# A change to a kernel

A Trainium2 kernel in raw Bass. Each change is traced through the code before it is run; then its result is given, and at the end why.

## The inputs

From the reference program:

~~~python
kernel_name = 'mk_perceiver_d1_seqx_r2_0ea943'
~~~

The reference program's inputs, by name, type and shape:

~~~text
x: float32 [2, 512, 512]
ctx_2048: float32 [2, 8192, 1024]
mask_BxS2_if0: int32 [2, 8192]
L0_xattn_W_in: float32 [512, 512]
L0_xattn_b_in: float32 [512]
L0_xattn_g_res: float32 [512]
L0_xattn_g_init: float32 [1024]
L0_attn_w_qkv: float32 [512, 1536]
L0_attn_b_qkv: float32 [1536]
L0_attn_w_out: float32 [512, 512]
L0_attn_b_out: float32 [512]
L0_ffn_Wg: float32 [512, 8]
L0_ffn_W1: float32 [8, 512, 1024]
L0_ffn_b1: float32 [8, 1024]
L0_ffn_W2: float32 [8, 1024, 512]
L0_ffn_b2: float32 [8, 512]
~~~

## The kernel

This version passes the check below. Parts that the changes do not touch are left out, as marked.

~~~python
import math
from contextlib import ExitStack
import concourse.bass as bass
from concourse import mybir
F32 = mybir.dt.float32
F32R = mybir.dt.float32r
BF16 = mybir.dt.bfloat16
I32 = mybir.dt.int32
U32 = mybir.dt.uint32
ALU = mybir.AluOpType
ACT = mybir.ActivationFunctionType
AX = mybir.AxisListType
P = 128
B, L, D = 2, 512, 512
T = B * L
NT = T // P
LT = L // P
DC = D // P
DG = 1024
NLEN = 8192
NJ = NLEN // P
HEADS, HD = D // 32, 32
WIN, STRIDE = 256, 128
NWIN = 2
AROWS = STRIDE * (NWIN - 1) + WIN
AT = AROWS // P
LAST_OF_WINDOW = [7, 8, 15, 16]
ORDER = [b * (L // P) + i for b in range(B) for i in range(AROWS // P)] + \
        [b * (L // P) + i for b in range(B) for i in range(AROWS // P, L // P)]
E, H = 8, 1024
HC = H // P
# ... lines 32 to 38 stand in the diff
FULL_TILES = 2 * T // P
LATE = SLOT_TILES - FULL_TILES
TC = SLOT_TILES + 1
WQ = 4
WCOLS = DC * H + HC * D
QCOLS = WCOLS // WQ
def perceiver_layer(nc, x_in, ctx_in, lens_in, w_in, b_in, g_res, g_init, w_qkv, b_qkv, w_out, b_out,
                    w_gate, w1, b1, w2, b2, out):
    x_rows = x_in.rearrange("b (i p) d -> p (b i) d", p=P)
    with ExitStack() as ctx:
        def sem(name):
            return ctx.enter_context(nc.semaphore(name))
# ... lines 51 to 53 left out
        banks = [t[:] for t in banks_lo] + [head_banks[:, h, :] for h in range(4)] + [t[:] for t in banks_hi]
        BASE = 16512
        K = 1024
        def place(name, shape, dtype, at):
            return nc.alloc_sbuf_tensor_at(name, shape, dtype, offset=BASE + at)
        x_res = place("x_res", [P, NT, D], F32, 0)
        SMALL, RAW, MID, BIG = 16 * K, 27 * K, 43 * K, 79 * K
# ... lines 61 to 71 left out
        before = small("before", [P, P], F32)
# ... lines 73 to 75 left out
        lnb = small("lnb", [P, 1], F32)
        iota16 = small("iota16", [P, 16], F32)
# ... lines 78 to 80 left out
        bn = small("bn", [P, NT, 6], F32)
        mv = small("mv", [P, NT, 2], F32)
        var_eps = small("var_eps", [P, NT], F32)
        sd = small("sd", [P, NT], F32)
        minus_half = small("minus_half", [P, NT], F32)
        rstd = small("rstd", [P, NT], F32)
        row_scale = small("row_scale", [P, NT], F32)
        row_shift = small("row_shift", [P, NT], F32)
        tmp8 = small("tmp8", [P, NT], F32)
        ctx_ss = small("ctx_ss", [P, NT], F32)
        ctx_rs = small("ctx_rs", [P, NT], F32)
        exp_first = small("exp_first", [P, 1], F32)
        prefix = small("prefix", [P, B], F32)
        ctx_sb = place("ctx_sb", [P, B * LT, DG], F32, BIG)
        patches = place("patches", [P, B * LT, D], F32, BIG + 32 * K)
        decay = place("decay", [P, B * LT, L], F32, BIG + 48 * K)
        w_in_sb = place("w_in_sb", [P, DC, D], F32, BIG + 64 * K)
        w_inT_hi = place("w_inT_hi", [P, DC, D], F32R, BIG + 72 * K)
        w_inT_lo = [place(f"w_inT_lo{k}", [P, D], F32R, at) for k, at in
                    enumerate((RAW + 12 * K, RAW + 14 * K, MID + 12 * K, MID + 14 * K))]
        hnT_hi = place("hnT_hi", [P, 2, DC, P], F32R, BIG + 80 * K)
        hnT_lo = place("hnT_lo", [P, 2, DC, P], F32R, BIG + 64 * K)
        hn = place("hn", [P, 2, D], F32, BIG + 84 * K)
        oh_hi = place("oh_hi", [P, B * NJ, 16], BF16, BIG + 88 * K)
        oh_lo = place("oh_lo", [P, B * NJ, 32], BF16, BIG + 92 * K)
        lens_f = place("lens_f", [P, B * NJ], F32, BIG + 100 * K)
        within = place("within", [P, B, NJ], F32, BIG + 100 * K + 512)
        bidx = place("bidx", [P, B * NJ], F32, BIG + 101 * K)
        wrap = place("wrap", [P, B * NJ], F32, BIG + 101 * K + 512)
# ... lines 110 to 118 stand in the diff
        squares = place("squares", [P, DG], F32, BIG + 119 * K)
        lens_i = place("lens_i", [P, B, NJ], I32, BIG + 123 * K + 512)
        hits = place("hits", [16, B, 32], F32, BIG + 124 * K)
        w_raw = place("w_raw", [P, 2, QCOLS], F32, RAW)
        wq_raw = [place(f"wq_raw{k}", [P, 3 * D], F32, at) for k, at in
                  enumerate((RAW, RAW + 6 * K, MID + 24 * K, MID + 30 * K))]
        b_v_row = small("b_v_row", [P, D], F32)
        b_out_row = small("b_out_row", [P, D], F32)
# ... lines 127 to 130 left out
        wq_hi = place("wq_hi", [P, DC, 3 * D], F32R, BIG)
        wq_lo = place("wq_lo", [P, DC, 3 * D], F32R, BIG + 88 * K)
        xn = place("xn", [P, 2, D], F32, BIG + 24 * K)
# ... lines 134 to 221 left out
        b2_row = place("b2_row", [P, 2, D], F32, MID + 24 * K)
        y_sb = place("y_sb", [P, 2, D], F32, MID + 28 * K)
        y_late = place("y_late", [P, LATE, D], F32, 0)
        w_hi = place("w_hi", [P, 2 * WCOLS], F32R, BIG)
        w_lo = place("w_lo", [P, 2 * WCOLS], F32R, BIG + 64 * K)
        x3_dram = nc.dram_tensor("x3_rows", (T + P, D), F32, kind="Internal").ap()
        out_rows = out.rearrange("b l d -> (b l) d")
        x_loaded, h_used = [sem(f"x_loaded{i}") for i in range(NT)], sem("h_used")
        lens_loaded, ctx_loaded = sem("lens_loaded"), [sem("ctx_loaded0"), sem("ctx_loaded1")]
        w_in_loaded, rows_loaded, g_res_loaded = sem("w_in_loaded"), sem("rows_loaded"), sem("g_res_loaded")
        consts, consts2 = sem("consts"), sem("consts2")
        vector_step, pool_step = sem("vector_step"), sem("pool_step")
        lens_scanned, prefix_done, onehots, hits_done, blocks_ready, rows_counted = (
            sem(n) for n in ("lens_scanned", "prefix_done", "onehots", "hits_done", "blocks_ready", "rows_counted"))
# ... lines 236 to 241 stand in the diff
        h_turned, hnT_hi_ready, hnT_lo_ready, embedded, x1_ready = (
            sem(n) for n in ("h_turned", "hnT_hi_ready", "hnT_lo_ready", "embedded", "x1_ready"))
        w_inT_hi_ready, ctx_scale = sem("w_inT_hi_ready"), sem("ctx_scale")
# ... lines 245 to 247 left out
        att_var, att_scale, xn_ready, xn_turned, xnT_hi_ready = (
            sem(n) for n in ("att_var", "att_scale", "xn_ready", "xn_turned", "xnT_hi_ready"))
# ... lines 250 to 257 left out
        projected, cols_loaded = sem("projected"), sem("cols_loaded")
# ... lines 259 to 281 left out
        class Steps:
            def __init__(self, eng, done):
                self.eng, self.done, self.count = eng, done, 0
            def step(self, ins):
                ins.then_inc(self.done, 1)
                self.count += 1
            def join(self):
                self.eng.wait_ge(self.done, self.count)
            def then(self, ins):
                self.step(ins)
                self.join()
        def unit_bank(b, u):
            return (0, 1, 6)[((2 * DC + AT) * b + u) % 3]
# ... lines 295 to 304 left out
        def _(sp):
            def w_quarter(e, q):
                if q < 2:
                    return w1[bass.ds(e, 1), q * 2 * P:(q + 1) * 2 * P, :].rearrange("a (k p) n -> p (a k) n", p=P)
                return w2[bass.ds(e, 1), (q - 2) * 4 * P:(q - 1) * 4 * P, :].rearrange("a (k p) n -> p (a k) n", p=P)
            def load_quarter(e, q):
# ... lines 311 to 319 stand in the diff
                if b == 0:
                    sp.dma_start(g_init_row[:], g_init[0:D].partition_broadcast(P)).then_inc(rows_loaded, 16)
                    sp.dma_start(b_in_row[:], b_in.partition_broadcast(P)).then_inc(rows_loaded, 16)
# ... lines 323 to 325 left out
            sp.dma_start(b_v_row[:], b_qkv[2 * D:3 * D].partition_broadcast(P)).then_inc(cols_loaded, 16)
            sp.dma_start(b_out_row[:], b_out.partition_broadcast(P)).then_inc(cols_loaded, 16)
            sp.dma_start(b_qk_col[:], b_qkv[0:2 * D].rearrange("(k p) -> p k", p=P),
                         allow_slow_non_contiguous=True).then_inc(cols_loaded, 16)
# ... lines 330 to 333 left out
            for i in range(NT):
                sp.wait_ge(x2_ready, i + 1)
                sp.dma_start(out_rows[i * P:(i + 1) * P, :], x_res[:, i, :]).then_inc(x2_stored, 16)
                sp.wait_ge(x3_ready, i + 1)
                sp.dma_start(x3_dram[i * P:(i + 1) * P, :], x3[:, i % 2, :]).then_inc(x3_stored[i % 2], 16)
                if i == 0:
                    sp.dma_start(x3_dram[T:T + P, :], x_res[:, 0, :]).then_inc(x2_stored, 16)
# ... lines 341 to 363 left out
            def load_next_expert(t):
# ... lines 365 to 375 left out
                with sp.Else():
                    for q in range(2):
                        sp.sem_inc(raw_loaded[q], 32)
# ... lines 379 to 411 left out
        def _(pool):
            pool.memset(ident[:], 0.0).then_inc(consts, 1)
            pool.memset(before[:], 1.0).then_inc(consts, 1)
            pool.memset(ones_bf[:], 1.0).then_inc(consts, 1)
            pool.memset(lnb[:], LOGP).then_inc(consts, 1)
            pool.memset(ones_f[:], 1.0).then_inc(consts, 1)
            pool.memset(diag16[:], 0.0).then_inc(consts, 1)
            pool.wait_ge(consts, 6)
            pool.affine_select(out=ident[:], in_=ident[:], compare_op=ALU.not_equal, fill=1.0, base=0,
                               pattern=[[-1, P]], channel_multiplier=1).then_inc(consts2, 1)
            pool.affine_select(out=before[:], in_=before[:], compare_op=ALU.is_gt, fill=0.0, base=0,
                               pattern=[[1, P]], channel_multiplier=-1).then_inc(consts2, 1)
            pool.affine_select(out=diag16[:], in_=diag16[:], compare_op=ALU.not_equal, fill=1.0, base=0,
                               pattern=[[-1, 16]], channel_multiplier=1).then_inc(consts2, 1)
            exact = dict(allow_small_or_imprecise_dtypes=True)
            pool.iota(s_col[:], [[P, LT]], base=0, channel_multiplier=1, **exact).then_inc(consts2, 1)
            pool.iota(iota16[:], [[1, 16]], base=0, channel_multiplier=0, **exact).then_inc(consts2, 1)
            pool.iota(iota32[:], [[1, 32]], base=0, channel_multiplier=0, **exact).then_inc(consts2, 1)
            roots = Steps(pool, pool_step)
            def scale_rows(i, var, scale):
                pool.wait_ge(var[0], var[1])
                roots.then(pool.tensor_scalar(tmp8[:, i:i + 1], mv[:, i, 1:2], LN_EPS, None, ALU.add))
                roots.then(pool.tensor_tensor(rstd[:, i:i + 1], tmp8[:, i:i + 1], minus_half[:, 0:1], ALU.pow))
                pool.tensor_scalar(row_shift[:, i:i + 1], mv[:, i, 0:1], rstd[:, i:i + 1], -1.0, ALU.mult,
                                   ALU.mult).then_inc(scale, 1)
# ... lines 437 to 447 stand in the diff
                roots.then(pool.tensor_scalar(ctx_rs[:, cols], ctx_ss[:, cols], 1.0 / DG, RMS_EPS, ALU.mult, ALU.add))
                pool.tensor_tensor(ctx_rs[:, cols], ctx_rs[:, cols], minus_half[:, 0:LT], ALU.pow).then_inc(ctx_scale, 1)
            def add_b_in(n):
# ... lines 451 to 475 stand in the diff
                                   in1=oT_hi[:, out_slot(n), :].bitcast(F32), op=ALU.subtract).then_inc(oT_lo_ready, 1)
            for i in range(NT):
                scale_rows(i, (x3_var, i + 1), x3_scale)
# ... lines 479 to 499 left out
            def add_rows(t, r, first=False):
# ... lines 501 to 506 left out
                pool.indirect_dma_start(out=out_rows, out_offset=bass.IndirectOffsetOnAxis(ap=add_at[r][:].bitcast(U32), axis=0),
                                        in_=y_sb[:, r, :], in_offset=None, bounds_check=T - 1, oob_is_err=False,
                                        compute_op=ALU.add).then_inc(y_stored[r], 16)
# ... lines 510 to 534 left out
            def late_add(k):
# ... lines 536 to 543 left out
                pool.indirect_dma_start(out=out_rows, out_offset=bass.IndirectOffsetOnAxis(ap=slot_token[:, t:t + 1].bitcast(U32), axis=0),
                                        in_=y_late[:, k, :], in_offset=None, bounds_check=T - 1, oob_is_err=False,
                                        compute_op=ALU.add).then_inc(late_stored[k], 16)
# ... lines 547 to 569 left out
                    ending(t)
                pool.nop(nofuse=True)
            late_tiles(FULL_TILES)
# ... lines 573 to 603 stand in the diff
                act.activation(wq_hi[:, k, :], wq_raw[k][:], ACT.Copy).then_inc(wq_hi_ready, 1)
            def keep_hnT_hi(n):
                act.wait_ge(h_turned, n + 1)
                if n >= 2:
                    act.wait_ge(h_used, n - 1)
                act.activation(hnT_hi[:, n % 2].rearrange("p k t -> p (k t)"), banks[3 + n % 2],
                               ACT.Copy).then_inc(hnT_hi_ready, 1)
            def keep_plug(b):
                act.wait_ge(scanned, b + 1)
                act.activation(plug[:, b, :], plug[:, b, :], ACT.Relu).then_inc(plug_ready, 1)
            def mark_late(n):
                b, k = divmod(ORDER[n], LT)
                act.wait_ge(plug_ready, b + 1)
                if n >= 2:
                    act.wait_ge(decay_ready, n - 1)
                act.activation(gap[:, n % 2, k * P:], plug[:, b, k * P:], ACT.Relu, bias=s_far[:, k:k + 1],
                               scale=-FAR).then_inc(marked, 1)
            def exp_gap_of(n):
                k = ORDER[n] % LT
# ... lines 623 to 690 stand in the diff
                    act.wait_ge(xn_turned, m - 1)
                if m == 0:
# ... lines 693 to 703 stand in the diff
                c = is_k * DC + g
                act.wait_ge(qk_summed, 2 * DC * b + u + 1)
                act.activation((qT, kT)[is_k][:, g, b * AROWS:(b + 1) * AROWS], banks[unit_bank(b, u)][:, 0:AROWS],
                               ACT.Identity, bias=b_qk_col[:, c:c + 1]).then_inc(qk_ready, 1)
            def keep_max(b):
                act.wait_ge(max_turned, b + 1)
                act.activation(maxT[:, b, :], banks[7][:, 0:WIN], ACT.Copy).then_inc(maxT_ready, 1)
            for u in range(2 * DC):
                keep_qk(0, u)
                if u < DC:
                    act.wait_ge(w_out_loaded, 16)
                    act.activation(w_out_hi[u][:], w_out_sb[:, u, :], ACT.Copy).then_inc(w_out_hi_ready, 1)
# ... lines 716 to 719 left out
            def exponents(n):
# ... lines 721 to 723 left out
                act.activation(probsT[:, n % 2].rearrange("p h a q -> p h (a q)"), head_banks[:], ACT.Exp,
                               scale=HD ** -0.5).then_inc(exp_done, 1)
# ... lines 726 to 729 left out
            def split_hi(base, q, n):
                act.wait_ge(raw_loaded[q % 2], 16 * (2 * n + q // 2) + 16)
                act.activation(w_hi[:, bass.ds(base + q * QCOLS, QCOLS)], w_raw[:, q % 2, :], ACT.Copy).then_inc(hi_split, 1)
            for i in range(NT):
# ... lines 734 to 737 left out
                act.activation(x3[:, i % 2, :], x_res[:, i, :], ACT.Identity, bias=row_shift[:, i:i + 1],
                               scale=rstd[:, i:i + 1]).then_inc(x3_ready, 1)
# ... lines 740 to 742 left out
            act.activation(exp_gap[:], exp_gap[:], ACT.Exp).then_inc(gap2_exp, 1)
            def take_x(t, r):
                act.wait_ge(xg_turned, t + 1)
                act.activation(xT_hi[:].rearrange("p k t -> p (k t)"), banks[5], ACT.Copy).then_inc(xT_hi_ready, 1)
# ... lines 747 to 752 left out
            def give_late(t):
# ... lines 754 to 756 left out
                act.activation(y_late[:, k, :], y_late[:, k, :], ACT.Copy, scale=slot_score[:, t:t + 1]).then_inc(y_scaled, 1)
            def give_y(t, r):
# ... lines 759 to 762 left out
                act.activation(y_sb[:, r, :], y_sb[:, r, :], ACT.Copy, scale=score_col[:, r:r + 1]).then_inc(y_scaled, 1)
            def tile(t, r, first=False, last=False):
# ... lines 765 to 785 left out
                with act.Else():
                    act.sem_inc(hi_split, WQ)
# ... lines 788 to 807 left out
        def _(dve):
            own = Steps(dve, vector_step)
            dve.wait_ge(consts, 6)
            dve.wait_ge(lens_loaded, 16)
            own.then(dve.tensor_copy(lens_f[:], lens_i[:].rearrange("p b j -> p (b j)")))
# ... lines 813 to 846 stand in the diff
                dve.scalar_tensor_tensor(w_inT_lo[k][:], banks[(1, 2, 5, 6)[k]], g_res_col[:, k:k + 1],
                                         w_inT_hi[:, k, :].bitcast(F32), ALU.mult, ALU.subtract).then_inc(w_in_ready, 1)
            def keep_hnT_lo(n):
                dve.wait_ge(hnT_hi_ready, n + 1)
                if n >= 2:
                    dve.wait_ge(h_used, n - 1)
                dve.tensor_tensor(hnT_lo[:, n % 2].rearrange("p k t -> p (k t)"), banks[3 + n % 2],
                                  hnT_hi[:, n % 2].rearrange("p k t -> p (k t)").bitcast(F32),
                                  ALU.subtract).then_inc(hnT_lo_ready, 1)
            def onehot_lo(b):
                dve.tensor_tensor(oh_lo[:, b * NJ:(b + 1) * NJ, :],
                                  cell_lo[:, b * NJ:(b + 1) * NJ].unsqueeze(2).to_broadcast([P, NJ, 32]),
                                  iota32[:].unsqueeze(1).to_broadcast([P, NJ, 32]), ALU.is_equal).then_inc(onehots, 1)
            def block_rows(b):
                dve.wait_ge(hits_done, b + 1)
                own.then(dve.tensor_scalar(hits[:, b, :], banks[1 + b][0:16, 0:32], 1.0, None, ALU.min))
                dve.tensor_tensor(blocks[:, b], hits[:, b, :].unsqueeze(1).to_broadcast([16, 16, 32]),
                                  diag16[:].unsqueeze(2).to_broadcast([16, 16, 32]), ALU.mult).then_inc(blocks_ready, 1)
            def scan_plug(b):
                dve.wait_ge(rows_counted, b + 1)
                dve.tensor_tensor_scan(plug[:, b, :], ones_f[:], banks[1 + b], -1.0, ALU.mult, ALU.add).then_inc(scanned, 1)
            def measure_gap(n):
                b, k = divmod(ORDER[n], LT)
                dve.wait_ge(marked, n + 1)
                dve.scalar_tensor_tensor(gap[:, n % 2, k * P:], plug[:, b, k * P:], s_col[:, k:k + 1],
                                         gap[:, n % 2, k * P:], ALU.subtract, ALU.add).then_inc(gap_ready, 1)
            def add_embed(n):
# ... lines 874 to 880 stand in the diff
                own.then(dve.bn_stats(bn[:, i, :], x_res[:, i, :]))
                dve.bn_aggr(mv[:, i, :], bn[:, i, :]).then_inc(att_var, 1)
            def keep_xnT_lo(m):
                dve.wait_ge(xnT_hi_ready, m + 1)
                dve.tensor_tensor(xnT_lo[:, :, m * P:(m + 1) * P], banks[3 + m % 2].rearrange("p (k t) -> p k t", k=DC),
                                  xnT_hi[:, :, m * P:(m + 1) * P].bitcast(F32), ALU.subtract).then_inc(xnT_lo_ready, 1)
            def split_wq_lo(k):
                dve.wait_ge(wq_hi_ready, k + 1)
# ... lines 889 to 946 stand in the diff
            own.then(dve.tensor_copy(slot_col_f[:], slot_col[:, 0:1]))
            dve.wait_ge(qk_summed, 1)
            own.step(dve.memset(max_row[:].rearrange("p b q h s x -> p (b q h s x)"), 0.0))
            own.step(dve.memset(ones_sum[:], 1.0))
            dve.tensor_scalar(slot_ones[:], iota16[:, 0:8].unsqueeze(2).to_broadcast([P, 8, P]), slot_col_f[:, 0:1], None,
                              ALU.is_equal).then_inc(slot_ones_ready, 1)
            own.join()
            dve.wait_ge(cols_loaded, 48)
            def keep_v(b, i):
                m = b * AT + i
                dve.wait_ge(v_summed, m + 1)
                dve.tensor_tensor(v_sb[:, m, :], banks[unit_bank(b, 2 * DC + i)], b_v_row[:], ALU.add).then_inc(v_ready, 1)
# ... lines 959 to 986 left out
            def keep_heads(n):
# ... lines 988 to 991 left out
                dve.tensor_tensor(o_f[:, n % 2, :], banks[n % 2][:, 0:WIN], sum_inv[:, n % 2, :],
                                  ALU.mult).then_inc(o_ready, 1)
# ... lines 994 to 1125 left out
            def take_y(t, r, first=False):
                dve.wait_ge(down_done, t + 1)
                dve.wait_ge(b2_loaded[r], 16 * (t // 2) + 16)
                if isinstance(t, int) and t >= FULL_TILES:
                    dve.wait_ge(x2_stored, 16 * (NT + 1))
                    dve.tensor_tensor(y_late[:, t - FULL_TILES, :], banks[4], b2_row[:, r, :], ALU.add).then_inc(y_added, 1)
# ... lines 1132 to 1134 left out
                dve.tensor_tensor(y_sb[:, r, :], banks[4], b2_row[:, r, :], ALU.add).then_inc(y_added, 1)
            def tile(t, r, first=False, last=False, begin=False):
# ... lines 1137 to 1158 left out
                with dve.Else():
                    dve.sem_inc(lo_split, WQ)
# ... lines 1161 to 1180 left out
            late_tiles(FULL_TILES)
        @block.tensor
        def _(pe):
# ... lines 1184 to 1191 stand in the diff
            def turn_h(n):
                pe.wait_ge(normed, n + 1)
                if n >= 2:
                    pe.wait_ge(hnT_lo_ready, n - 1)
                for k in range(DC):
                    last = pe.transpose(banks[3 + n % 2][:, k * P:(k + 1) * P], hn[:, n % 2, k * P:(k + 1) * P], ident[:])
# ... lines 1198 to 1218 stand in the diff
                pe.wait_ge(xn_ready, m + 1)
                if m >= 2:
                    pe.wait_ge(xnT_lo_ready, m - 1)
                else:
                    pe.wait_ge(hnT_lo_ready, NT - 1 + m)
                for k in range(DC):
# ... lines 1225 to 1231 stand in the diff
                                     start=(j == 0), stop=(j == NJ - 1))
                last.then_inc(hits_done, 1)
            def spread_rows(b):
# ... lines 1235 to 1272 stand in the diff
            pe.wait_ge(wq_lo_ready, DC)
            pe.wait_ge(xnT_lo_ready, B * AT)
            pe.wait_ge(x1_ready, NT - 1)
            part_pairs = ((wq_hi, xnT_hi), (wq_hi, xnT_lo), (wq_lo, xnT_hi))
            def free_unit_bank(b, u):
                if u >= 3:
                    if u - 3 < 2 * DC:
                        pe.wait_ge(qk_ready, 2 * DC * b + u - 2)
                    else:
                        pe.wait_ge(v_ready, AT * b + u - 2 - 2 * DC)
                elif b > 0:
                    pe.wait_ge(v_ready, AT * (b - 1) + u + AT - 2)
            def project_qk(b, u):
# ... lines 1286 to 1288 left out
                for k in range(DC):
                    for n, (w, xt) in enumerate(part_pairs):
# ... lines 1291 to 1524 left out
~~~

## The check

Each version is built for the chip and then run in the instruction-level simulator with its race detector on. The run must end, and the outputs must be finite and agree with the reference within bounds. A version can fail by a data race, a semaphore race, a deadlock, NaN or inf, wrong values, a read of memory that it has not written, or a refusal by the build. The simulator fills memory that was never written with NaN and refuses most reads of bytes that still belong to an earlier tile.

## Change 1, to the kernel above

~~~diff
--- before.py
+++ after.py
@@ -32,7 +32,9 @@
 LN_EPS = 1e-5
 RMS_EPS = 1e-5
 FAR = 1000.0
-EMBED_BANKS = (5, 6, 0, 7)
+EMBED_BANKS = (5, 6, 0, 7, 1, 2, 5, 7)
+ROOT_SETS = ((0, 1, 2), (4, 5, 6, 3, 7))
+SET_COLS = (slice(0, 3), slice(3, NT))
 LOGP = -0.001
 DT = -math.log(-math.expm1(LOGP))
 SLOT_TILES = 2 * T // P + E - 1
@@ -110,9 +112,9 @@
         cell = place("cell", [P, B * NJ], I32, BIG + 102 * K)
         cell_hi = place("cell_hi", [P, B * NJ], I32, BIG + 102 * K + 512)
         cell_lo = place("cell_lo", [P, B * NJ], I32, BIG + 123 * K)
-        plug = place("plug", [P, B, L], F32, BIG + 103 * K)
-        ones_f = place("ones_f", [P, L], F32, BIG + 107 * K)
-        gap = place("gap", [P, 2, L], F32, BIG + 109 * K)
+        gap = place("gap", [P, 2, L], F32, BIG + 103 * K)
+        plug = place("plug", [P, B, L], F32, BIG + 107 * K)
+        ones_f = place("ones_f", [P, L], F32, BIG + 111 * K)
         blocks = place("blocks", [16, B, 16, 32], BF16, BIG + 113 * K)
         b_in_row = place("b_in_row", [P, D], F32, BIG + 126 * K)
         g_init_row = place("g_init_row", [P, D], F32, BIG + 117 * K)
@@ -236,6 +238,7 @@
         ctx_summed, ctx_gained, patches_ready = sem("ctx_summed"), sem("ctx_gained"), sem("patches_ready")
         var_ready, rooted, scales_ready, normed, xb_ready = (
             sem(n) for n in ("var_ready", "rooted", "scales_ready", "normed", "xb_ready"))
+        cells_ready, rows_hot = sem("cells_ready"), sem("rows_hot")
         scanned, plug_ready, marked = sem("scanned"), sem("plug_ready"), sem("marked")
         gap_ready, decay_ready = sem("gap_ready"), sem("decay_ready")
         w_in_turned, w_in_ready = sem("w_in_turned"), sem("w_in_ready")
@@ -311,9 +314,11 @@
                 n = H if q < 2 else D
                 sp.dma_start(w_raw[:, q % 2, :].rearrange("p (k n) -> p k n", n=n),
                              w_quarter(e, q)).then_inc(raw_loaded[q % 2], 16)
-            for i in range(0, NT, 2):
+            for i in (0, 2):
                 sp.dma_start(x_res[:, i, :], x_rows[:, i, :]).then_inc(x_loaded[i], 16)
             sp.dma_start(w_in_sb[:], w_in.rearrange("(j p) d -> p j d", p=P)).then_inc(w_in_loaded, 16)
+            for i in ROOT_SETS[1]:
+                sp.dma_start(x_res[:, i, :], x_rows[:, i, :]).then_inc(x_loaded[i], 16)
             for b in range(B):
                 sp.dma_start(ctx_sb[:, b * LT:(b + 1) * LT, :],
                              ctx_in[b, 0:L, :].rearrange("(k p) d -> p k d", p=P)).then_inc(ctx_loaded[b], 16)
@@ -437,11 +442,10 @@
             roots.step(pool.memset(minus_half[:], -0.5))
             pool.wait_ge(consts2, 6)
             pool.tensor_scalar(s_far[:], s_col[:], FAR, None, ALU.mult).then_inc(consts2, 1)
-            def gain_ctx(b):
-                pool.wait_ge(ctx_loaded[b], 16)
-                for i in range(b * LT, (b + 1) * LT):
-                    pool.tensor_tensor(out=patches[:, i, :], in0=ctx_sb[:, i, 0:D], in1=g_init_row[:],
-                                       op=ALU.mult).then_inc(ctx_gained, 1)
+            def gain_ctx(i):
+                pool.wait_ge(ctx_loaded[i // LT], 16)
+                pool.tensor_tensor(out=patches[:, i, :], in0=ctx_sb[:, i, 0:D], in1=g_init_row[:],
+                                   op=ALU.mult).then_inc(ctx_gained, 1)
             def root_ctx(b):
                 cols = slice(b * LT, (b + 1) * LT)
                 pool.wait_ge(ctx_summed, (b + 1) * LT)
@@ -451,25 +455,50 @@
                 i = ORDER[n]
                 pool.wait_ge(normed, n + 1)
                 pool.tensor_tensor(out=x_res[:, i, :], in0=x_res[:, i, :], in1=b_in_row[:], op=ALU.add).then_inc(xb_ready, 1)
-            pool.wait_ge(rows_loaded, 32)
-            gain_ctx(0)
-            root_ctx(0)
-            add_b_in(0)
-            gain_ctx(1)
-            add_b_in(1)
-            root_ctx(1)
-            for n in range(2, NT):
-                add_b_in(n)
-            pool.wait_ge(cols_loaded, 48)
-            scale_rows(ORDER[0], (att_var, 1), att_scale)
-            for n, i in enumerate(ORDER):
-                if n + 1 < B * AT:
-                    scale_rows(ORDER[n + 1], (att_var, n + 2), att_scale)
+            def add_b_out(n):
+                i = ORDER[n]
                 pool.wait_ge(x1_ready, n + 1)
                 if n < B * AT:
                     pool.wait_ge(xn_ready, n + 1)
                 pool.tensor_tensor(out=x_res[:, i, :], in0=x_res[:, i, :], in1=b_out_row[:],
                                    op=ALU.add).then_inc(xo_ready, 1)
+            def scale_xn(n):
+                scale_rows(ORDER[n], (att_var, n + 1), att_scale)
+            pool.wait_ge(cells_ready, 1)
+            pool.tensor_tensor(out=oh_hi[:], in0=cell_hi[:].unsqueeze(2).to_broadcast([P, B * NJ, 16]),
+                               in1=iota16[:].unsqueeze(1).to_broadcast([P, B * NJ, 16]), op=ALU.is_equal
+                               ).then_inc(rows_hot, 1)
+            pool.wait_ge(rows_loaded, 32)
+            gain_ctx(0)
+            add_b_in(0)
+            gain_ctx(1)
+            root_ctx(0)
+            gain_ctx(2)
+            gain_ctx(3)
+            add_b_in(1)
+            gain_ctx(4)
+            gain_ctx(5)
+            add_b_in(2)
+            add_b_in(3)
+            gain_ctx(6)
+            gain_ctx(7)
+            root_ctx(1)
+            add_b_in(4)
+            scale_xn(0)
+            add_b_in(5)
+            add_b_in(6)
+            scale_xn(1)
+            pool.wait_ge(cols_loaded, 48)
+            add_b_out(0)
+            scale_xn(2)
+            add_b_out(1)
+            scale_xn(3)
+            scale_xn(4)
+            add_b_out(2)
+            add_b_in(7)
+            scale_xn(5)
+            for n in range(3, NT):
+                add_b_out(n)
             for n in range(B * NWIN * DC):
                 pool.wait_ge(oT_hi_ready, n + 1)
                 pool.tensor_tensor(out=oT_lo[:, out_slot(n), :], in0=o_f[:, n % 2, :],
@@ -573,31 +602,35 @@
         @block.scalar
         def _(act):
             act.dma_start(lens_i[:], lens_in.rearrange("b (p j) -> p b j", p=P)).then_inc(lens_loaded, 16)
-            for i in range(1, NT, 2):
-                act.dma_start(x_res[:, i, :], x_rows[:, i, :]).then_inc(x_loaded[i], 16)
+            act.dma_start(x_res[:, 1, :], x_rows[:, 1, :]).then_inc(x_loaded[1], 16)
             act.dma_start(g_res_col[:], g_res.rearrange("(k p) -> p k", p=P), allow_slow_non_contiguous=True).then_inc(g_res_loaded, 16)
-            act.wait_ge(var_ready, 1)
-            act.activation(sd[:], var_eps[:], ACT.Sqrt).then_inc(rooted, 1)
+            def root_rows(n):
+                cols = SET_COLS[n // 2]
+                act.wait_ge(var_ready, n + 1)
+                act.activation(sd[:, cols], var_eps[:, cols], ACT.Sqrt).then_inc(rooted, 1)
             def keep_w_inT_hi(k):
                 act.wait_ge(w_in_turned, k + 1)
                 act.activation(w_inT_hi[:, k, :], banks[(1, 2, 5, 6)[k]], ACT.Copy,
                                scale=g_res_col[:, k:k + 1]).then_inc(w_inT_hi_ready, 1)
             def norm_row(n):
+                act.wait_ge(scales_ready, 1 if ORDER[n] in ROOT_SETS[0] else 2)
                 if n >= 2:
                     act.wait_ge(h_turned, n - 1)
                 i = ORDER[n]
-                act.activation(hn[:, n % 2, :], x_res[:, i, :], ACT.Identity, bias=row_shift[:, i:i + 1],
-                               scale=row_scale[:, i:i + 1]).then_inc(normed, 1)
+                c = (ROOT_SETS[0] + ROOT_SETS[1]).index(i)
+                act.activation(hn[:, n % 2, :], x_res[:, i, :], ACT.Identity, bias=row_shift[:, c:c + 1],
+                               scale=row_scale[:, c:c + 1]).then_inc(normed, 1)
             def sum_ctx(n):
                 act.wait_ge(ctx_loaded[n // LT], 16)
                 if n > 0:
                     act.wait_ge(ctx_summed, n)
                 act.activation(squares[:], ctx_sb[:, n, :], ACT.Square, accum_out=ctx_ss[:, n:n + 1]).then_inc(ctx_summed, 1)
-            def scale_ctx(b):
-                act.wait_ge(ctx_scale, b + 1)
-                for i in range(b * LT, (b + 1) * LT):
-                    act.activation(patches[:, i, :], patches[:, i, :], ACT.Copy,
-                                   scale=ctx_rs[:, i:i + 1]).then_inc(patches_ready, 1)
+            def scale_ctx(n):
+                i = ORDER[n]
+                act.wait_ge(ctx_scale, i // LT + 1)
+                act.wait_ge(ctx_gained, i + 1)
+                act.activation(patches[:, i, :], patches[:, i, :], ACT.Copy,
+                               scale=ctx_rs[:, i:i + 1]).then_inc(patches_ready, 1)
             def split_wq(k):
                 act.wait_ge(ctx_gained, (2, 3, 5, 6)[k])
                 act.wait_ge(wq_loaded[k], 16)
@@ -623,68 +656,11 @@
                 act.wait_ge(gap_ready, n + 1)
                 act.activation(decay[:, ORDER[n], k * P:], gap[:, n % 2, k * P:], ACT.Exp, bias=lnb[:],
                                scale=-DT).then_inc(decay_ready, 1)
-            act.wait_ge(g_res_loaded, 16)
-            keep_w_inT_hi(0)
-            keep_w_inT_hi(1)
-            act.wait_ge(var_ready, 2)
-            act.activation(sd[:], var_eps[:], ACT.Sqrt).then_inc(rooted, 1)
-            keep_w_inT_hi(2)
-            act.wait_ge(scales_ready, 1)
-            norm_row(0)
-            keep_w_inT_hi(3)
-            norm_row(1)
-            act.wait_ge(consts, 6)
-            act.activation(exp_first[:], lnb[:], ACT.Exp)
-            keep_hnT_hi(0)
-            norm_row(2)
-            keep_hnT_hi(1)
-            sum_ctx(0)
-            norm_row(3)
-            sum_ctx(1)
-            sum_ctx(2)
-            keep_hnT_hi(2)
-            sum_ctx(3)
-            norm_row(4)
-            keep_hnT_hi(3)
-            scale_ctx(0)
-            act.wait_ge(consts2, 7)
-            sum_ctx(4)
-            keep_plug(0)
-            mark_late(0)
-            mark_late(1)
-            sum_ctx(5)
-            exp_gap_of(0)
-            norm_row(5)
-            keep_hnT_hi(4)
-            exp_gap_of(1)
-            mark_late(2)
-            sum_ctx(6)
-            sum_ctx(7)
-            exp_gap_of(2)
-            keep_plug(1)
-            mark_late(3)
-            mark_late(4)
-            keep_hnT_hi(5)
-            norm_row(6)
-            scale_ctx(1)
-            exp_gap_of(3)
-            exp_gap_of(4)
-            mark_late(5)
-            mark_late(6)
-            norm_row(7)
-            keep_hnT_hi(6)
-            exp_gap_of(5)
-            exp_gap_of(6)
-            mark_late(7)
-            keep_hnT_hi(7)
-            exp_gap_of(7)
-            split_wq(0)
-            split_wq(1)
             def keep_xnT(m):
                 act.wait_ge(xn_turned, m + 1)
                 act.activation(xnT_hi[:, :, m * P:(m + 1) * P], banks[3 + m % 2].rearrange("p (k t) -> p k t", k=DC),
                                ACT.Copy).then_inc(xnT_hi_ready, 1)
-            for m in range(B * AT):
+            def norm_xn(m):
                 i = ORDER[m]
                 act.wait_ge(att_scale, m + 1)
                 if m >= 2:
@@ -693,11 +669,84 @@
                     act.wait_ge(ctx_gained, NT)
                 act.activation(xn[:, m % 2, :], x_res[:, i, :], ACT.Identity, bias=row_shift[:, i:i + 1],
                                scale=rstd[:, i:i + 1]).then_inc(xn_ready, 1)
-                if m >= 1:
-                    keep_xnT(m - 1)
-                if m in (1, 2):
-                    split_wq(m + 1)
-            keep_xnT(B * AT - 1)
+            root_rows(0)
+            root_rows(1)
+            norm_row(0)
+            act.wait_ge(g_res_loaded, 16)
+            keep_w_inT_hi(0)
+            norm_row(1)
+            keep_hnT_hi(0)
+            keep_w_inT_hi(1)
+            keep_w_inT_hi(2)
+            keep_w_inT_hi(3)
+            norm_row(2)
+            keep_hnT_hi(1)
+            sum_ctx(0)
+            sum_ctx(1)
+            sum_ctx(2)
+            keep_hnT_hi(2)
+            root_rows(2)
+            root_rows(3)
+            act.wait_ge(consts, 6)
+            act.activation(exp_first[:], lnb[:], ACT.Exp)
+            sum_ctx(3)
+            norm_row(3)
+            norm_row(4)
+            scale_ctx(0)
+            sum_ctx(4)
+            sum_ctx(5)
+            keep_hnT_hi(3)
+            keep_plug(0)
+            act.wait_ge(consts2, 7)
+            mark_late(0)
+            norm_row(5)
+            sum_ctx(6)
+            scale_ctx(1)
+            exp_gap_of(0)
+            keep_hnT_hi(4)
+            norm_row(6)
+            mark_late(1)
+            keep_hnT_hi(5)
+            mark_late(2)
+            norm_row(7)
+            sum_ctx(7)
+            keep_plug(1)
+            scale_ctx(2)
+            exp_gap_of(1)
+            mark_late(3)
+            exp_gap_of(2)
+            keep_hnT_hi(6)
+            keep_hnT_hi(7)
+            mark_late(4)
+            scale_ctx(3)
+            exp_gap_of(3)
+            mark_late(5)
+            split_wq(0)
+            exp_gap_of(4)
+            scale_ctx(4)
+            mark_late(6)
+            exp_gap_of(5)
+            norm_xn(0)
+            mark_late(7)
+            scale_ctx(5)
+            norm_xn(1)
+            scale_ctx(6)
+            split_wq(1)
+            keep_xnT(0)
+            exp_gap_of(6)
+            exp_gap_of(7)
+            norm_xn(2)
+            split_wq(2)
+            keep_xnT(1)
+            keep_xnT(2)
+            norm_xn(3)
+            norm_xn(4)
+            scale_ctx(7)
+            keep_xnT(3)
+            split_wq(3)
+            norm_xn(5)
+            keep_xnT(4)
+            keep_xnT(5)
             act.wait_ge(cols_loaded, 48)
             def keep_qk(b, u):
                 g, is_k = divmod(u, 2)
@@ -813,34 +862,47 @@
             for b in range(B):
                 dve.tensor_tensor_scan(within[:, b, :], ones_f[:, 0:NJ], lens_f[:, b * NJ:(b + 1) * NJ], 0.0,
                                        ALU.mult, ALU.add).then_inc(lens_scanned, 1)
-            for i in range(NT):
+            def stats_in(i):
+                c = (ROOT_SETS[0] + ROOT_SETS[1]).index(i)
                 dve.wait_ge(x_loaded[i], 16)
-                own.step(dve.bn_stats(bn[:, i, :], x_res[:, i, :]))
-            own.join()
-            for i in range(NT):
-                own.step(dve.bn_aggr(mv[:, i, :], bn[:, i, :]))
-            own.join()
-            dve.tensor_scalar(var_eps[:], mv[:, :, 1], LN_EPS, None, ALU.add).then_inc(var_ready, 1)
+                own.step(dve.bn_stats(bn[:, c, :], x_res[:, i, :]))
+            def first_roots(n):
+                c0, c1 = SET_COLS[n].start, SET_COLS[n].stop
+                own.join()
+                for c in range(c0, c1):
+                    own.step(dve.bn_aggr(mv[:, c, :], bn[:, c, :]))
+                own.join()
+                dve.tensor_scalar(var_eps[:, c0:c1], mv[:, c0:c1, 1], LN_EPS, None, ALU.add).then_inc(var_ready, 1)
+            def second_roots(n):
+                cols = SET_COLS[n]
+                dve.wait_ge(rooted, 2 * n + 1)
+                own.then(dve.reciprocal(rstd[:, cols], sd[:, cols]))
+                own.then(dve.tensor_tensor(tmp8[:, cols], rstd[:, cols], rstd[:, cols], ALU.mult))
+                own.then(dve.tensor_tensor(tmp8[:, cols], tmp8[:, cols], mv[:, cols, 1], ALU.mult))
+                dve.tensor_scalar(var_eps[:, cols], tmp8[:, cols], RMS_EPS, None, ALU.add).then_inc(var_ready, 1)
+            def row_scales(n):
+                cols = SET_COLS[n]
+                dve.wait_ge(rooted, 2 * n + 2)
+                own.then(dve.reciprocal(tmp8[:, cols], sd[:, cols]))
+                own.then(dve.tensor_tensor(row_scale[:, cols], tmp8[:, cols], rstd[:, cols], ALU.mult))
+                dve.scalar_tensor_tensor(row_shift[:, cols], mv[:, cols, 0], -1.0, row_scale[:, cols], ALU.mult,
+                                         ALU.mult).then_inc(scales_ready, 1)
+            for i in ROOT_SETS[0]:
+                stats_in(i)
+            first_roots(0)
             dve.wait_ge(prefix_done, 1)
             own.then(dve.tensor_copy(prefix[:], banks[0][:, 0:B]))
+            second_roots(0)
             for b in range(B):
                 own.step(dve.tensor_scalar(bidx[:, b * NJ:(b + 1) * NJ], within[:, b, :], prefix[:, b:b + 1], -1.0,
                                            ALU.add, ALU.add))
             own.join()
+            row_scales(0)
             own.then(dve.tensor_scalar(wrap[:], bidx[:], 0.0, float(L), ALU.is_lt, ALU.mult))
             own.then(dve.tensor_tensor(cell[:], bidx[:], wrap[:], ALU.add))
             own.step(dve.tensor_scalar(cell_hi[:], cell[:], 5, None, ALU.arith_shift_right))
-            own.step(dve.tensor_scalar(cell_lo[:], cell[:], 31, None, ALU.bitwise_and))
-            dve.wait_ge(rooted, 1)
-            own.then(dve.reciprocal(rstd[:], sd[:]))
-            own.then(dve.tensor_tensor(tmp8[:], rstd[:], rstd[:], ALU.mult))
-            own.then(dve.tensor_tensor(tmp8[:], tmp8[:], mv[:, :, 1], ALU.mult))
-            dve.tensor_scalar(var_eps[:], tmp8[:], RMS_EPS, None, ALU.add).then_inc(var_ready, 1)
-            dve.wait_ge(rooted, 2)
-            own.then(dve.reciprocal(tmp8[:], sd[:]))
-            own.then(dve.tensor_tensor(row_scale[:], tmp8[:], rstd[:], ALU.mult))
-            dve.scalar_tensor_tensor(row_shift[:], mv[:, :, 0], -1.0, row_scale[:], ALU.mult,
-                                     ALU.mult).then_inc(scales_ready, 1)
+            own.then(dve.tensor_scalar(cell_lo[:], cell[:], 31, None, ALU.bitwise_and))
+            dve.sem_inc(cells_ready, 1)
             def keep_w_inT_lo(k):
                 dve.wait_ge(w_in_turned, k + 1)
                 dve.wait_ge(w_inT_hi_ready, k + 1)
@@ -874,7 +936,7 @@
                 i = ORDER[n]
                 dve.wait_ge(embedded, n + 1)
                 dve.wait_ge(xb_ready, n + 1)
-                dve.tensor_tensor(x_res[:, i, :], x_res[:, i, :], banks[EMBED_BANKS[n % 4]], ALU.add).then_inc(x1_ready, 1)
+                dve.tensor_tensor(x_res[:, i, :], x_res[:, i, :], banks[EMBED_BANKS[n]], ALU.add).then_inc(x1_ready, 1)
             def row_stats(n):
                 i = ORDER[n]
                 dve.wait_ge(x1_ready, n + 1)
@@ -889,58 +951,66 @@
                 dve.tensor_tensor(wq_lo[:, k, :], wq_raw[k][:], wq_hi[:, k, :].bitcast(F32),
                                   ALU.subtract).then_inc(wq_lo_ready, 1)
             dve.wait_ge(consts2, 6)
-            dve.tensor_tensor(oh_hi[:], cell_hi[:].unsqueeze(2).to_broadcast([P, B * NJ, 16]),
-                              iota16[:].unsqueeze(1).to_broadcast([P, B * NJ, 16]), ALU.is_equal).then_inc(onehots, 1)
             dve.wait_ge(g_res_loaded, 16)
-            for k in range(DC):
-                keep_w_inT_lo(k)
+            stats_in(4)
+            keep_w_inT_lo(0)
+            stats_in(5)
             keep_hnT_lo(0)
+            keep_w_inT_lo(1)
+            keep_w_inT_lo(2)
+            keep_w_inT_lo(3)
             onehot_lo(0)
+            stats_in(6)
+            stats_in(3)
+            stats_in(7)
+            first_roots(1)
             keep_hnT_lo(1)
+            second_roots(1)
+            keep_hnT_lo(2)
+            row_scales(1)
+            block_rows(0)
             onehot_lo(1)
-            block_rows(0)
-            keep_hnT_lo(2)
-            block_rows(1)
             scan_plug(0)
             keep_hnT_lo(3)
+            block_rows(1)
             measure_gap(0)
+            keep_hnT_lo(4)
+            add_embed(0)
             measure_gap(1)
             scan_plug(1)
-            keep_hnT_lo(4)
+            keep_hnT_lo(5)
             measure_gap(2)
+            row_stats(0)
+            keep_hnT_lo(6)
             measure_gap(3)
-            keep_hnT_lo(5)
+            add_embed(1)
             measure_gap(4)
-            add_embed(0)
-            add_embed(1)
-            row_stats(0)
+            row_stats(1)
+            keep_hnT_lo(7)
             measure_gap(5)
-            measure_gap(6)
-            keep_hnT_lo(6)
             add_embed(2)
-            row_stats(1)
-            measure_gap(7)
-            keep_hnT_lo(7)
-            row_stats(2)
             split_wq_lo(0)
             add_embed(3)
+            row_stats(2)
             row_stats(3)
+            add_embed(4)
+            measure_gap(6)
+            row_stats(4)
+            measure_gap(7)
+            split_wq_lo(1)
+            keep_xnT_lo(0)
+            add_embed(5)
+            keep_xnT_lo(1)
+            keep_xnT_lo(2)
+            row_stats(5)
             dve.wait_ge(decay_ready, NT)
-            keep_xnT_lo(0)
-            add_embed(4)
-            row_stats(4)
-            keep_xnT_lo(1)
-            add_embed(5)
-            row_stats(5)
-            split_wq_lo(1)
-            keep_xnT_lo(2)
             split_wq_lo(2)
             keep_xnT_lo(3)
+            add_embed(6)
             split_wq_lo(3)
-            add_embed(6)
             keep_xnT_lo(4)
+            keep_xnT_lo(5)
             add_embed(7)
-            keep_xnT_lo(5)
             own.then(dve.tensor_copy(slot_col[:, 0:1], s_col[:, 0:1]))
             own.then(dve.tensor_scalar(slot_col[:, 1:2], slot_col[:, 0:1], 31, None, ALU.bitwise_and))
             own.then(dve.tensor_scalar(slot_col[:, 0:1], slot_col[:, 1:2], 1, None, ALU.arith_shift_right))
@@ -1184,8 +1254,7 @@
             pe.wait_ge(consts2, 6)
             pe.wait_ge(lens_scanned, 2)
             pe.matmul(banks[0][:, 0:B], before[:], within[:, :, NJ - 1], start=True, stop=True).then_inc(prefix_done, 1)
-            pe.wait_ge(w_in_loaded, 16)
-            for k in range(DC):
+            def turn_w_in(k):
                 for j in range(DC):
                     last = pe.transpose(banks[(1, 2, 5, 6)[k]][:, j * P:(j + 1) * P], w_in_sb[:, j, k * P:(k + 1) * P], ident[:])
                 last.then_inc(w_in_turned, 1)
@@ -1198,21 +1267,23 @@
                 last.then_inc(h_turned, 1)
             def embed(n):
                 pe.wait_ge(hnT_lo_ready, n + 1)
-                if n >= 4:
-                    pe.wait_ge(x1_ready, n - 3)
+                if n in (4, 5):
+                    pe.wait_ge(scanned, n - 3)
+                elif n >= 6:
+                    pe.wait_ge(x1_ready, (1, 4)[n - 6])
                 for k in range(DC):
                     for part, (h, w) in enumerate(((hnT_hi, w_inT_hi[:, k, :]), (hnT_hi, w_inT_lo[k][:]),
                                                    (hnT_lo, w_inT_hi[:, k, :]))):
-                        last = pe.matmul(banks[EMBED_BANKS[n % 4]], h[:, n % 2, k, :], w,
+                        last = pe.matmul(banks[EMBED_BANKS[n]], h[:, n % 2, k, :], w,
                                          start=(k == 0 and part == 0), stop=False)
                 last.then_inc(h_used, 1)
             def depool(n):
                 b, li = divmod(ORDER[n], LT)
                 for k in range(li + 1):
                     if li == k:
-                        pe.wait_ge(patches_ready, b * LT + k + 1)
+                        pe.wait_ge(patches_ready, n + 1)
                         pe.wait_ge(decay_ready, n + 1)
-                    last = pe.matmul(banks[EMBED_BANKS[n % 4]], decay[:, b * LT + k, li * P:(li + 1) * P],
+                    last = pe.matmul(banks[EMBED_BANKS[n]], decay[:, b * LT + k, li * P:(li + 1) * P],
                                      patches[:, b * LT + k, :], start=False, stop=(k == li))
                 last.then_inc(embedded, 1)
             def turn_xn(m):
@@ -1225,7 +1296,8 @@
                     last = pe.transpose(banks[3 + m % 2][:, k * P:(k + 1) * P], xn[:, m % 2, k * P:(k + 1) * P], ident[:])
                 last.then_inc(xn_turned, 1)
             def count_hits(b):
-                pe.wait_ge(onehots, b + 2)
+                pe.wait_ge(rows_hot, 1)
+                pe.wait_ge(onehots, b + 1)
                 for j in range(NJ):
                     n = b * NJ + j
                     last = pe.matmul(banks[1 + b][0:16, 0:32], oh_hi[:, n, :], oh_lo[:, n, :],
@@ -1235,38 +1307,43 @@
                 pe.wait_ge(blocks_ready, b + 1)
                 pe.matmul(banks[1 + b], ones_bf[0:16, :], blocks[:, b].rearrange("p a c -> p (a c)"),
                           start=True, stop=True).then_inc(rows_counted, 1)
+            pe.wait_ge(w_in_loaded, 16)
+            turn_w_in(0)
+            turn_w_in(1)
             turn_h(0)
+            turn_w_in(2)
+            turn_w_in(3)
             turn_h(1)
+            turn_h(2)
             pe.wait_ge(w_in_ready, DC)
             embed(0)
             count_hits(0)
-            turn_h(2)
             embed(1)
+            turn_h(3)
             spread_rows(0)
+            embed(2)
+            turn_h(4)
             count_hits(1)
-            turn_h(3)
-            embed(2)
-            spread_rows(1)
-            turn_h(4)
             embed(3)
             turn_h(5)
             depool(0)
-            depool(1)
+            spread_rows(1)
             embed(4)
             turn_h(6)
-            depool(2)
             embed(5)
             turn_h(7)
+            depool(1)
+            depool(2)
+            embed(6)
             depool(3)
             depool(4)
+            embed(7)
             turn_xn(0)
+            turn_xn(1)
             depool(5)
-            turn_xn(1)
-            embed(6)
             turn_xn(2)
-            embed(7)
+            depool(6)
             turn_xn(3)
-            depool(6)
             turn_xn(4)
             depool(7)
             turn_xn(5)
~~~

### Trace

1. Hunks in order.
 - Constants: `EMBED_BANKS` grows to eight entries; `ROOT_SETS` and `SET_COLS` split the row statistics 3 + 5.
 - Placement: `gap` to BIG+103K, `plug` to 107K, `ones_f` to 111K.
 - Semaphores `cells_ready` and `rows_hot` are added.
 - sp: loads x tiles 0 and 2, then `w_in_sb`, then tiles 4, 5, 6, 3, 7. act loads only tile 1.
 - pool: `gain_ctx` per tile; `oh_hi` is built here; `add_b_in`, `scale_xn` and `add_b_out` are interleaved.
 - act: `root_rows`, per-tile `scale_ctx`, `norm_xn`, new call order.
 - dve: statistics per set; `keep_w_inT_lo`, `keep_hnT_lo`, `measure_gap` and `keep_xnT_lo` reordered; the `decay_ready` wait comes later.
 - pe: the w_in loop becomes `turn_w_in(k)`, mixed with `turn_h`; embed waits and the patches wait change.

2. Placement. `gap` is 2·512·4 = 4K, so 103–107K; `plug` 107–111K; `ones_f` 2K, 111–113K; `blocks` starts at 113K. None of the three overlaps another, and `cell_hi` ends at 103K. `wq_lo` is 24K from 88K, in chunks 88–94, 94–100, 100–106 and 106–112K. Chunks 2 and 3 cover gap, plug and part of ones_f. They are written after `dve.wait_ge(decay_ready, NT)`, which follows every act read of gap and plug. Chunks 0 and 1 cover `oh_hi` and `oh_lo`; dve has passed `hits_done` 2 in `block_rows(1)` by then. `xnT_lo`'s address is left out, so its move ahead of the `decay_ready` wait is not judged.

3. Root semaphores. `first_roots(0)` brings `var_ready` to 1 and `root_rows(0)` brings `rooted` to 1. `second_roots(0)` waits rooted 1 and raises `var_ready` to 2; `root_rows(1)` gives rooted 2, and `row_scales(0)` waits for 2. Set 1 uses 3 and 4 in the same way. ORDER is 0, 1, 2, 4, 5, 6, 3, 7, equal to the concatenated sets, so column c = n. Could pool's `scale_xn` overwrite a `row_shift` column still to be read? `scale_xn(1)` onward follows `add_b_in(6)`, hence normed ≥ 7, and the column for n = 7 is never rescaled there. `scale_xn(0)` writes column 0, read by `norm_row(0)`, after normed 5. Those columns are safe.

4. `oh_hi` on pool: `cells_ready` is raised after `own.then` on `cell_lo`, whose join also counts the `cell_hi` step. `iota16` is covered by pool's own `consts2` wait. pe waits `rows_hot` 1 and `onehots` b+1 before `count_hits`. These operands are in SBUF, so GpSimd may read them.

5. Embed banks. n = 4 on bank 1 waits scanned 1 and n = 5 on bank 2 waits scanned 2, the last readers of those banks. n = 6 reuses bank 5 after x1_ready 1 (n = 0). n = 7 reuses bank 7 after x1_ready 4 (n = 3). Bank 0 for n = 2 follows `hnT_lo_ready` 3, which dve reaches only after copying the prefix out of bank 0. Each reuse has its wait.

6. `depool(n)` waits `patches_ready` n+1; act issues `scale_ctx` in the same n order. For n = 6 (tile 3), k runs 0 to 3: tiles 0–2 were n = 0, 1, 2 and tile 3 is n = 6, so 7 increments cover all four.

7. The split w_in loop. The removed form turned all four k before any `turn_h`. Which bytes does `turn_w_in` read? `w_in_sb[:, j, k * P:(k + 1) * P]` for j = 0..3, so every k reads row block j = 0. `w_in_sb` is placed at BIG+64K, 4·512·4 = 8K, occupying 64–72K. Block j = 0 is 64–66K.

8. Who else writes 64–66K? `hnT_lo` is placed at `BIG + 64 * K`, size 2·4·128·4 = 4K, so 64–68K. `hnT_lo[:, 0]` is exactly 64–66K, the j = 0 block, and `hnT_lo[:, 1]` is the j = 1 block. The writer is `keep_hnT_lo(n)` on dve.

9. Is `keep_hnT_lo(0)` ordered after `turn_w_in(2)` and `turn_w_in(3)`? The dve list is now `stats_in(4)`, `keep_w_inT_lo(0)`, `stats_in(5)`, `keep_hnT_lo(0)`, `keep_w_inT_lo(1)`, and on to 3. Before `keep_hnT_lo(0)`, dve has waited for `w_in_turned` only to 1 and for `w_inT_hi_ready` only to 1. Its own wait is `hnT_hi_ready` 1.

10. What does `hnT_hi_ready` 1 imply? act runs `norm_row(0)`, `keep_w_inT_hi(0)`, `norm_row(1)`, `keep_hnT_hi(0)`, and only then `keep_w_inT_hi(1)`. So act has waited w_in_turned 1 and h_turned 1. On pe, `h_turned` 1 is raised by the last transpose of `turn_h(0)`, after `turn_w_in(0)` and `turn_w_in(1)` but before `turn_w_in(2)` and `turn_w_in(3)`. `keep_hnT_lo(0)` is therefore ordered after only the first two.

11. Could pe be held back instead? `turn_w_in(2)` contains no wait, and its only successor before `turn_h(1)` is `turn_w_in(3)`. Neither waits on `hnT_lo_ready`; the first pe wait on it is in `turn_h(2)`. So no edge exists in either direction between pe reading columns k = 2, 3 of block j = 0 and dve overwriting them. The Trainium skill states that the engines run in parallel and meet only at semaphores, and that unsynchronised access to the same memory is a hazard.

12. Does the old order close it? There, all four `keep_w_inT_lo(k)` came before `keep_hnT_lo(0)` on dve, each with `dve.wait_ge(w_in_turned, k + 1)`, so w_in_turned 4 preceded the write. That protection is what the reorder moved behind the write. `hnT_lo[:, 1]` in `keep_hnT_lo(1)` still follows `keep_w_inT_lo(3)` and is safe.

13. Could something stop the run before this? Start-up chain: pe needs `w_in_loaded` 16, then normed 1; act needs scales_ready 1 from `row_scales(0)`, which needs rooted 2 and x tiles 0, 1, 2. None of these waits depends on `keep_hnT_lo(0)`, so no cycle precedes the conflict. `split_wq` thresholds 2, 3, 5, 6 match the 4K ctx tiles under each 6K chunk, and `gain_ctx` runs 0..7 in order.

14. Weighing: the one fault found is the unordered write of `hnT_lo[:, 0]` over `w_in_sb[:, 0, :]` while `turn_w_in(2)` and `turn_w_in(3)` still read it. The ordering is missing on every schedule and lies early in the kernel. Wrong transposed weights could follow if dve got there first, but the race detector should report the access pair first. The forecast is a data race in SBUF.

Verdict before the run: it fails with a data race (chance of passing: 4 in 100).

### Result

The version was refused by the build.

~~~text
AssertionError: tensor_tensor on nc.gpsimd: is_equal with in0 dt.int32, in1 dt.float32 and out dt.bfloat16 has no Pool-engine datapath: with a floating-point out the Pool engine runs only pow, or add, subtract and mult on floating-point inputs (neuron-cc: NCC_IBIR766 "the Pool engine only supports pow/add/subtract/mult for float TensorTensor", or NCC_IXCG966 / NCC_IXCG083 when in0 is a 32- or 64-bit integer); use nc.vector.tensor_tensor
  line 1599, in kernel: perceiver_layer(nc, *args)
  line 416, in perceiver_layer: @block.gpsimd
  line 468, in _: pool.tensor_tensor(out=oh_hi[:], in0=cell_hi[:].unsqueeze(2).to_broadcast([P, B * NJ, 16]),
~~~

## Trying a fix

The message rejects the Pool `is_equal` at line 468: `in0` is the int32 `cell_hi`, `in1` the float32 `iota16`, and `out` the bfloat16 `oh_hi`. With a floating-point output, Pool has no comparison datapath. The change set this off by moving the `oh_hi` build from `dve` to `pool`; step 4 checked only memory access and ordering. `count_hits` needs that bfloat16 operand, so the same `tensor_tensor` comparison goes back to the Vector engine, after `consts2` 6, and raises `rows_hot`. `cells_ready` then has no user. No other printed added Pool operation makes this comparison. The refusal hid the race of steps 8 to 12: `keep_hnT_lo(0)` must follow `keep_w_inT_lo(3)`, whose wait for `w_in_turned` 4 covers every read of `w_in_sb`.

~~~diff
--- before.py
+++ after.py
@@ -239,5 +239,5 @@
         var_ready, rooted, scales_ready, normed, xb_ready = (
             sem(n) for n in ("var_ready", "rooted", "scales_ready", "normed", "xb_ready"))
-        cells_ready, rows_hot = sem("cells_ready"), sem("rows_hot")
+        rows_hot = sem("rows_hot")
         scanned, plug_ready, marked = sem("scanned"), sem("plug_ready"), sem("marked")
         gap_ready, decay_ready = sem("gap_ready"), sem("decay_ready")
@@ -465,8 +465,4 @@
             def scale_xn(n):
                 scale_rows(ORDER[n], (att_var, n + 1), att_scale)
-            pool.wait_ge(cells_ready, 1)
-            pool.tensor_tensor(out=oh_hi[:], in0=cell_hi[:].unsqueeze(2).to_broadcast([P, B * NJ, 16]),
-                               in1=iota16[:].unsqueeze(1).to_broadcast([P, B * NJ, 16]), op=ALU.is_equal
-                               ).then_inc(rows_hot, 1)
             pool.wait_ge(rows_loaded, 32)
             gain_ctx(0)
@@ -903,5 +899,4 @@
             own.step(dve.tensor_scalar(cell_hi[:], cell[:], 5, None, ALU.arith_shift_right))
             own.then(dve.tensor_scalar(cell_lo[:], cell[:], 31, None, ALU.bitwise_and))
-            dve.sem_inc(cells_ready, 1)
             def keep_w_inT_lo(k):
                 dve.wait_ge(w_in_turned, k + 1)
@@ -952,12 +947,14 @@
                                   ALU.subtract).then_inc(wq_lo_ready, 1)
             dve.wait_ge(consts2, 6)
+            dve.tensor_tensor(oh_hi[:], cell_hi[:].unsqueeze(2).to_broadcast([P, B * NJ, 16]),
+                              iota16[:].unsqueeze(1).to_broadcast([P, B * NJ, 16]), ALU.is_equal).then_inc(rows_hot, 1)
             dve.wait_ge(g_res_loaded, 16)
             stats_in(4)
             keep_w_inT_lo(0)
             stats_in(5)
-            keep_hnT_lo(0)
             keep_w_inT_lo(1)
             keep_w_inT_lo(2)
             keep_w_inT_lo(3)
+            keep_hnT_lo(0)
             onehot_lo(0)
             stats_in(6)
~~~

The comparison returns to the engine that ran it in the passing version, and `count_hits` still gets `rows_hot` 1. The moved `keep_hnT_lo(0)` waits behind `w_in_turned` 4; `turn_w_in(2)`, `turn_w_in(3)` and `keep_w_inT_hi(1)` to `keep_w_inT_hi(3)` need no `hnT_lo_ready`, so no cycle appears. The remaining risk is the unprinted placement of `xnT_hi` and `xnT_lo`, whose writes the change moved earlier. The printed waits form no cycle, so a pass is likelier than not. Chance of passing: 77 in 100.

The patched version passed the check.

The run confirms that the patched version passes the check; it was not run on a chip. The patch cures the refusal but gives up the `oh_hi` build on Pool. No run tested the reorder alone; a wait for `w_in_turned` 4 before `keep_hnT_lo(0)` would be a narrower mend. "Pool has no comparison datapath" says too much: the message concerns `tensor_tensor`, and Pool's `affine_select` compares into float32 `ident`.

## Why change 1 failed

The deciding rule comes from the message: a Pool `tensor_tensor` with a floating-point out runs only `pow`, or add, subtract and mult on floating-point inputs. In the passing kernel the comparison stood on the Vector engine, so the rule did not apply to it. The race follows another rule: a write over bytes that another engine reads must be ordered after the last of those reads, by a wait of its own or through a chain of waits. Before the change, `keep_w_inT_lo(3)` ahead of `keep_hnT_lo(0)` supplied such a wait.

On a chip. The build refuses this version, so no program exists and nothing reaches a chip.

On a chip. The build refuses this version, so no program exists and nothing reaches a chip.

The trace in hindsight. Step 4 went wrong. It closed the new `pool.tensor_tensor` with "These operands are in SBUF, so GpSimd may read them". That tests memory access but not whether the engine has the operation for those dtypes. The other printed Pool `tensor_tensor` calls use only `mult`, `add`, `subtract` or `pow`, so this was the one new kind.

The race in steps 8 to 12 follows from the code, but no run showed it: the build stopped the failing version first, and the patched version has `keep_hnT_lo(0)` after `keep_w_inT_lo(3)`. Step 14 called it the one fault and made it the forecast only because the refusal was missed; step 13 had asked what could stop the run earlier and looked at semaphore waits alone.

To carry over. When an elementwise instruction moves from the Vector engine to the Pool engine, check its operation together with all its operand dtypes, besides the memory and the semaphores: per the message, a Pool `tensor_tensor` with a floating-point out has no comparison.
